# A change to a kernel

A Trainium2 kernel in raw Bass. Each change is traced through the code before it is run; then its result is given, and at the end why.

## The inputs

From the reference program:

~~~python
kernel_name = 'mk_adj_resnorm_d1_adj_r2_20b569'
_drawn_inputs = setup_inputs
def setup_inputs(seed: int=0):
    np.random.seed(seed)
    _w = jnp.asarray
    def _rec_inputs():
        import jax
        import jax.numpy as jnp
        _gk = jax.random.key(seed)
        x = 0.0002141 + 1 * jax.random.normal(jax.random.fold_in(_gk, 1), (8192, 128), jnp.float32)
        _a = jax.random.bernoulli(jax.random.fold_in(_gk, 2), 0.000976562, (8192, 8192))
        _a = jnp.logical_or(_a, jnp.swapaxes(_a, -1, -2))
        _a = jnp.logical_or(_a, jnp.eye(8192, dtype=bool))
        adj = _a.astype(jnp.int32)
        return (x, adj)
    x, adj = _rec_inputs()
    def _L0_gnn_setup():
        import jax, jax.numpy as jnp
        import numpy as np
        N, IN_DIM, OUT_DIM, K = (3072, 128, 32, 4)
        NEG_SLOPE = 0.2
        key = jax.random.key(seed)
        k1, k2, k3, k4 = jax.random.split(key, 4)
        h = jax.random.normal(k1, (N, IN_DIM), dtype=jnp.float32)
        adj = jax.random.randint(k2, (N, N), 0, 2, dtype=jnp.int32)
        W = jax.random.normal(k3, (OUT_DIM * K, IN_DIM), dtype=jnp.float32) * (1.414 / np.sqrt(IN_DIM))
        a = jax.random.normal(k4, (K, 2 * OUT_DIM), dtype=jnp.float32) * (1.414 / np.sqrt(OUT_DIM))
        return {'h': h, 'adj': adj, 'W': W, 'a': a}
    _L0_gnn_all = _L0_gnn_setup()
    _L0_gnn_in = {k: v for k, v in _L0_gnn_all.items() if k in ('W', 'a')}
    del _L0_gnn_all
    return {'x': x, 'adj': adj, 'L0_gnn_W': _L0_gnn_in['W'], 'L0_gnn_a': _L0_gnn_in['a']}
def setup_inputs(seed=0):
    import zlib
    import numpy as np
    out = dict(_drawn_inputs(seed))
    spreads = {}
    factors = {}
    for name, (base, spread) in spreads.items():
        noise = np.random.default_rng([zlib.crc32(name.encode()), seed]).standard_normal(out[name].shape)
        drawn = base * np.exp(spread * noise) if base else spread * noise
        out[name] = jnp.asarray(drawn.astype(out[name].dtype))
    for name, factor in factors.items():
        out[name] = (out[name] * factor).astype(out[name].dtype)
    return out
~~~

## The kernel

This version passes the check below.

~~~python
from contextlib import ExitStack
import concourse.bass as bass
from concourse import mybir
def gat_layernorm(nc, x, adj, W, a, out):
    fp32, bf16, fp16, i32 = mybir.dt.float32, mybir.dt.bfloat16, mybir.dt.float16, mybir.dt.int32
    u8, i8, fp8 = mybir.dt.uint8, mybir.dt.int8, mybir.dt.float8e4
    ALU = mybir.AluOpType
    ACT = mybir.ActivationFunctionType
    AX = mybir.AxisListType
    P = 128
    N, D_IN = x.shape
    HEADS, D_OUT = a.shape[0], a.shape[1] // 2
    D_ALL = HEADS * D_OUT
    SLOPE, EPS = 0.2, 1e-5
    STEEP = 2.0 ** 40
    EXPONENT_BITS = 0x7F800000
    TINY = 1e-37
    ONES = 0x01010101
    U, E = 2, 2
    IB = U * E
    ROWS = IB * P
    GROUPS = N // ROWS
    QUADS = N // ROWS
    JB = N // P
    XT = N // ROWS
    NA = 4
    N8 = 2
    NS = 4
    NL = 2
    WORDS = ROWS * IB // 4
    HC = D_OUT + 1
    BP, FP = 3, 2
    BC, FC = BP * HC, FP * HC
    CH = BC + FC
    CHUNKS = IB * HEADS
    PER_BANK = 512 // CH
    BANKS = -(-CHUNKS // PER_BANK)
    USED = PER_BANK * CH
    PC = D_ALL + 2 * HEADS
    TJ = 512 // (HEADS * HC)
    UNITS = -(-JB // TJ)
    NU = BANKS // 2
    NX = 4
    DVE_TILES = [(3, 3), (2, 3)]
    POOL_TILES = [(3, 2), (2, 2), (1, 2), (3, 1), (2, 1)]
    ACT_TILES = [(n, h) for n in range(IB) for h in range(HEADS) if (n, h) not in DVE_TILES + POOL_TILES]
    ctx = ExitStack()
    with ctx:
        def sb(name, shape, dt):
            return ctx.enter_context(nc.sbuf_tensor(name, shape, dt))
        def sem(name):
            return ctx.enter_context(nc.semaphore(name))
        G_words = sb("G", [P, JB, HEADS * BC], bf16)
        G = G_words[:, :, :].rearrange("p j (h s c) -> p j h s c", h=HEADS, s=BP)
        F = sb("F", [P, JB, HEADS, FP, HC], fp16)
        s_all = sb("s_all", [P, 2, HEADS, ROWS], fp32)
        adj_t = sb("adj_t", [P, NA, IB, ROWS], i32)
        edge = sb("edge", [P, N8, IB, ROWS], i8)
        step = sb("step", [P, NS, HEADS, WORDS], i32)
        rest = sb("rest", [P, NL, HEADS, WORDS], i32)
        xr = sb("xr", [P, 2, IB, D_IN], fp32)
        res, y = xr[:, 0], xr[:, 1]
        edge16 = edge[:, :, :, :].bitcast(bf16)
        step_u8, step_f8, rest_f8 = (
            t[:, :, :, :].bitcast(dt).rearrange("p n h (u i e) -> p n h u i e", u=U, e=E)
            for t, dt in ((step, u8), (step, fp8), (rest, fp8)))
        S_words = step[:, :, :, :].rearrange("p n h w -> p (n h w)").bitcast(fp32)
        w_sb, identf, proj = S_words[:, 0:D_IN], S_words[:, D_IN:D_IN + P], S_words[:, D_IN + P:D_IN + P + PC]
        a_blk = sb("a_blk", [P, 2 * HEADS], fp32)
        identb = sb("identb", [P, P], bf16)
        zeros = sb("zeros", [P, 2], bf16)
        a_col = sb("a_col", [P, 2], fp32)
        sd = sb("sd", [P, 2, JB, HEADS], fp32)
        d_steep, d_neg = sd[:, 0], sd[:, 1]
        x_sb = adj_t[:, :, :, :].rearrange("p n b r -> p (n b r)").bitcast(fp32).rearrange(
            "p (t b f) -> p t b f", t=XT, b=IB)
        Bv, Fv = (s_all[:, 1, h, 0:JB * HEADS].rearrange("p (j h) -> p j h", h=HEADS) for h in range(2))
        alpha = sb("alpha", [P, JB, HEADS], fp32)
        beta = sb("beta", [P, JB, HEADS], fp32)
        d_part = sb("d_part", [P, HEADS], fp32)
        d_max = sb("d_max", [P, HEADS], fp32)
        wh_part = sb("wh_part", [P, 2 * XT], fp32)
        wh_big = sb("wh_big", [P, 2], fp32)
        sigma = sb("sigma", [P, 2], fp32)
        late = sb("late", [P, CHUNKS * CH], fp32)
        xT = late[:, 0:NX * ROWS].rearrange("p (n r) -> p n r", n=NX)
        zs = late[:, 0:JB * HEADS].rearrange("p (j h) -> p j h", h=HEADS)
        left = late[:, JB * HEADS:JB * HEADS + NU * TJ * HEADS * HC].rearrange("p (n j h c) -> p n j h c", n=NU, h=HEADS, c=HC)
        s_rows = late[:, NX * ROWS:NX * ROWS + 2 * P].rearrange("p (n r) -> p n r", n=2)
        acc_sb = late[:, :].rearrange("p (k c) -> p k c", c=CH)
        rden = sb("rden", [P, IB, HEADS], fp32)
        stats = sb("stats", [P, IB, 6], fp32)
        mv = sb("mv", [P, IB, 2], fp32)
        rstd = sb("rstd", [P, IB], fp32)
        eps_t = sb("eps_t", [P, 1], fp32)
        shift = sb("shift", [P, IB], fp32)
        half_t = sb("half_t", [P, IB], fp32)
        Wh = G_words[:, :, :].bitcast(fp32)[:, :, 0:HEADS * HC].rearrange("p j (h c) -> p j h c", h=HEADS)
        bank = [ctx.enter_context(nc.psum_tensor(f"bank{n}", [P, 512], fp32)) for n in range(8)]
        acc, tr = bank[0:BANKS], bank[BANKS:8]
        wide_G, wide_F = ([acc[2 * n + k][:, 0:TJ * HEADS * HC].rearrange("p (j h c) -> p j h c", h=HEADS, c=HC)
                           for n in range(NU)] for k in range(2))
        edgeT16 = [t[:, :].bitcast(bf16).rearrange("p (u i) -> p u i", u=U) for t in tr]
        edgeT8 = [t[:, :].bitcast(i8).rearrange("p (u i e) -> p u i e", u=U, e=E) for t in tr]
        edgeT = [t[:, :].bitcast(i32).unsqueeze(1).to_broadcast([P, HEADS, WORDS]) for t in tr]
        sT = nc.dram_tensor("sT_scratch", [HEADS, N], fp32, kind="Internal").ap()
        x_v = x.rearrange("(t u p e) f -> t p u e f", u=U, p=P, e=E)
        o_v = out.rearrange("(t u p e) f -> t p u e f", u=U, p=P, e=E)
        adj_v = adj.rearrange("(g u p e) (q n) -> g q p u e n", u=U, p=P, e=E, n=ROWS)
        sT_v = sT.rearrange("h (t n) -> t h n", n=ROWS)
        sT_rows = sT.rearrange("h (n j p) -> n j h p", n=2, p=P)
        def blocks(t):
            return t.rearrange("p (u e) f -> p u e f", u=U)
        consts_set = sem("consts_set")
        w_loaded = sem("w_loaded")
        a_set = sem("a_set")
        x_loaded = [sem(f"x_loaded{n}") for n in range(XT)]
        xT_psum = sem("xT_psum")
        xT_copied = sem("xT_copied")
        wT_psum = sem("wT_psum")
        proj_set = sem("proj_set")
        wh_psum = sem("wh_psum")
        wh_copied = sem("wh_copied")
        sT_psum = sem("sT_psum")
        s_copied = sem("s_copied")
        s_stored = sem("s_stored")
        s_loaded = [sem(f"s_loaded{n}") for n in range(2)]
        d_part_set = sem("d_part_set")
        d_max_set = sem("d_max_set")
        args_set = sem("args_set")
        d_set = sem("d_set")
        exps_set = sem("exps_set")
        wide_set = sem("wide_set")
        G0_set = sem("G0_set")
        F0_set = sem("F0_set")
        left_set = sem("left_set")
        G1_set = sem("G1_set")
        G2_set = sem("G2_set")
        f_set = sem("f_set")
        adj_loaded = [sem(f"adj_loaded{n}") for n in range(NA)]
        edge_set = sem("edge_set")
        transposed = sem("transposed")
        act_compared = sem("act_compared")
        pool_compared = sem("pool_compared")
        dve_compared = sem("dve_compared")
        step_set = sem("step_set")
        rest_set = sem("rest_set")
        rest_done = sem("rest_done")
        acc_done = sem("acc_done")
        acc_act = sem("acc_act")
        res_loaded = sem("res_loaded")
        var_set = sem("var_set")
        low_set = sem("low_set")
        top_set = sem("top_set")
        rden_set = sem("rden_set")
        sum_set = sem("sum_set")
        rstd_set = sem("rstd_set")
        shift_set = sem("shift_set")
        y_set = sem("y_set")
        stored = sem("stored")
        dve_chain = sem("dve_chain")
        def chunks_of(b):
            return min(PER_BANK, CHUNKS - b * PER_BANK)
        def quad_no(g, q):
            return g * QUADS + q
        def unit(m):
            return slice(m * TJ, min(m * TJ + TJ, JB))
        def at(eng, n):
            return n if isinstance(n, int) else eng.snap(n)
        block = ctx.enter_context(nc.Block())
        LEAD = 4
        CLOSING = (2, 3, 4, 5, 6, 7, 9, 10)
        S_QUADS = (6, 8, 10, 12)
        SCALED = 15
        def done(n):
            return n + LEAD
        @block.sync
        def _(sync):
            sync.sem_inc(stored, 16 * LEAD)
            sync.dma_start(w_sb, W[:, :]).then_inc(w_loaded, 16)
            for side in range(2):
                sync.dma_start(a_col[:, side:side + 1], a[:, side * D_OUT:(side + 1) * D_OUT].rearrange("h (c o) -> h c o", o=1)
                               ).then_inc(w_loaded, 16)
            for t in range(XT):
                sync.dma_start(blocks(x_sb[:, t]), x_v[t]).then_inc(x_loaded[t], 16)
            def load_s(g, n, h):
                src = sT_v[g, h:h + 1].unsqueeze(0).to_broadcast([P, 1, ROWS])
                sync.dma_start(s_all[:, n, h:h + 1], src).then_inc(s_loaded[n], 16)
            def load_adj(g, q):
                k = quad_no(g, q)
                if k < NA:
                    sync.wait_ge(xT_psum, (k + 1) * XT // NA)
                else:
                    sync.wait_ge(edge_set, k - NA + 1)
                for u in range(U):
                    sync.dma_start(adj_t[:, q % NA, u * E:(u + 1) * E], adj_v[g, q, :, u]).then_inc(adj_loaded[q % NA], 16)
            def store_rows(g):
                sync.wait_ge(y_set, done(g + 1))
                sync.dma_start(o_v[g], blocks(y)).then_inc(stored, 16)
            def load_rows(g):
                sync.dma_start(blocks(res), x_v[g]).then_inc(res_loaded, 16)
            for g in range(GROUPS):
                for q in range(QUADS):
                    load_adj(g, q)
                    if g == 0 and q + 1 == NA:
                        for n in range(2):
                            sync.wait_ge(s_copied, n + 1)
                            sync.dma_start(sT_rows[n], s_rows[:, n]).then_inc(s_stored, 16)
                        sync.wait_ge(s_stored, 32)
                        for h in range(HEADS):
                            load_s(0, 0, h)
                    if q == 4 and g > 0:
                        if g > 1:
                            store_rows(g - 2)
                        load_rows(g - 1)
                    if q in S_QUADS and g + 1 < GROUPS:
                        if g == 0:
                            sync.wait_ge(wide_set, UNITS)
                        else:
                            sync.wait_ge(rest_done, quad_no(g, 0))
                        load_s(g + 1, (g + 1) % 2, S_QUADS.index(q))
            store_rows(GROUPS - 2)
            load_rows(GROUPS - 1)
            store_rows(GROUPS - 1)
            sync.wait_ge(stored, 16 * done(GROUPS))
        @block.gpsimd
        def _(pool):
            nc.gpsimd.memset(a_blk[:, :], 0.0)
            nc.gpsimd.memset(zeros[:, :], 0.0)
            nc.gpsimd.memset(eps_t[:, :], EPS)
            nc.gpsimd.memset(half_t[:, :], -0.5)
            nc.gpsimd.memset(Wh[:, :, :, D_OUT], 1.0)
            nc.gpsimd.memset(identb[:, :], 0.0)
            nc.gpsimd.memset(identf, 0.0).then_inc(consts_set, 1)
            pool.wait_ge(consts_set, 1)
            nc.gpsimd.affine_select(out=identb[:, :], in_=identb[:, :], compare_op=ALU.not_equal, fill=1.0,
                                    base=0, pattern=[[-1, P]], channel_multiplier=1).then_inc(consts_set, 1)
            nc.gpsimd.affine_select(out=identf, in_=identf, compare_op=ALU.not_equal, fill=1.0,
                                    base=0, pattern=[[-1, P]], channel_multiplier=1).then_inc(consts_set, 1)
            def take_edges(k):
                pool.wait_ge(adj_loaded[k % NA], 16 * U * (k // NA + 1))
                if k >= N8:
                    pool.wait_ge(transposed, k - N8 + 1)
                nc.gpsimd.tensor_scalar(edge[:, k % N8], adj_t[:, k % NA], 1.0, -1.0, ALU.min, ALU.max).then_inc(edge_set, 1)
            def close(g, part):
                top, low = acc_sb[:, :, 0:HC], acc_sb[:, :, BC:BC + HC]
                def per_row(v, width):
                    return v.rearrange("p b h -> p (b h)").unsqueeze(2).to_broadcast([P, CHUNKS, width])
                rows = slice(g * IB, (g + 1) * IB)
                if part == 0:
                    pool.wait_ge(acc_act, done((g + 2) * BANKS))
                    nc.gpsimd.tensor_tensor(low, low, acc_sb[:, :, BC + HC:CH], ALU.add).then_inc(low_set, 1)
                elif part == 1:
                    nc.gpsimd.tensor_tensor(top, top, acc_sb[:, :, HC:2 * HC], ALU.add).then_inc(top_set, 1)
                elif part == 2:
                    pool.wait_ge(low_set, 2 * g + 1)
                    nc.gpsimd.tensor_tensor(low, low, per_row(beta[:, rows, :], HC), ALU.mult).then_inc(low_set, 1)
                elif part == 3:
                    pool.wait_ge(top_set, 4 * g + 1)
                    nc.gpsimd.tensor_tensor(top, top, acc_sb[:, :, 2 * HC:BC], ALU.add).then_inc(top_set, 1)
                elif part == 4:
                    pool.wait_ge(top_set, 4 * g + 2)
                    nc.gpsimd.tensor_tensor(top, top, per_row(alpha[:, rows, :], HC), ALU.mult).then_inc(top_set, 1)
                elif part == 5:
                    pool.wait_ge(top_set, 4 * g + 3)
                    pool.wait_ge(low_set, 2 * g + 2)
                    nc.gpsimd.tensor_tensor(top, top, low, ALU.add).then_inc(top_set, 1)
                elif part == 6:
                    pool.wait_ge(rden_set, g + 1)
                    pool.wait_ge(stored, 16 * done(g))
                    nc.gpsimd.tensor_tensor(y.rearrange("p b (h c) -> p (b h) c", h=HEADS), top[:, :, 0:D_OUT],
                                            per_row(rden[:, :, :], D_OUT), ALU.mult).then_inc(sum_set, 1)
                else:
                    pool.wait_ge(sum_set, 2 * g + 1)
                    pool.wait_ge(res_loaded, 16 * g + 16)
                    nc.gpsimd.tensor_tensor(y, y, res, ALU.add).then_inc(sum_set, 1)
            def inverse_deviation(g):
                pool.wait_ge(var_set, done(g + 1))
                nc.gpsimd.tensor_tensor(rstd[:, :], mv[:, :, 1], half_t[:, :], ALU.pow).then_inc(rstd_set, 1)
            for k in range(N8):
                take_edges(k)
            pool.wait_ge(d_part_set, 1)
            nc.gpsimd.partition_all_reduce(d_max[:, :], d_part[:, :], P, bass.bass_isa.ReduceOp.max).then_inc(d_max_set, 1)
            pool.wait_ge(d_part_set, 2)
            nc.gpsimd.partition_all_reduce(wh_big[:, 1:2], wh_big[:, 0:1], P, bass.bass_isa.ReduceOp.max).then_inc(d_max_set, 1)
            for m in range(UNITS):
                pool.wait_ge(G1_set, m + 1)
                blk = unit(m)
                nc.gpsimd.tensor_tensor(G[:, blk, :, 2, :], left[:, m % NU, 0:blk.stop - blk.start], G[:, blk, :, 1, :],
                                        ALU.subtract).then_inc(G2_set, 1)
            pool.wait_ge(d_set, 1)
            for g in range(GROUPS):
                if POOL_TILES:
                    pool.wait_ge(s_loaded[g % 2], 16 * HEADS * (g // 2 + 1))
                for q in range(QUADS):
                    k = quad_no(g, q)
                    if POOL_TILES:
                        if k >= NS:
                            pool.wait_ge(rest_done, k - NS + 1)
                        for n, h in POOL_TILES:
                            last = nc.gpsimd.tensor_scalar(step_u8[:, k % NS, h, n // E, :, n % E], s_all[:, g % 2, h],
                                                           STEEP, d_steep[:, q * IB + n, h:h + 1], ALU.mult, ALU.add)
                        last.then_inc(pool_compared, 1)
                    if k + N8 < GROUPS * QUADS:
                        take_edges(k + N8)
                    if q in CLOSING and g > 0:
                        close(g - 1, CLOSING.index(q))
                    if q == 13 and g > 0:
                        inverse_deviation(g - 1)
            for part in range(len(CLOSING)):
                close(GROUPS - 1, part)
            inverse_deviation(GROUPS - 1)
        @block.scalar
        def _(act):
            act.sem_inc(acc_act, BANKS + LEAD)
            act.sem_inc(y_set, LEAD)
            act.wait_ge(consts_set, 1)
            nc.scalar.activation(sigma[:, 0:1], eps_t[:, :], ACT.Exp)
            def copy_x(t):
                act.wait_ge(xT_psum, t + 1)
                if t >= NX:
                    act.wait_ge(wh_psum, t - NX + 1)
                nc.scalar.copy(xT[:, t % NX], tr[t % 2][:, :]).then_inc(xT_copied, 1)
            for t in range(XT):
                copy_x(t)
                if t == 1:
                    act.wait_ge(wT_psum, 1)
                    nc.scalar.copy(proj, acc[BANKS - 1][:, 0:PC]).then_inc(proj_set, 1)
            act.wait_ge(args_set, 1)
            nc.scalar.activation(Fv[:, :, :], Bv[:, :, :], ACT.Exp, scale=SLOPE).then_inc(exps_set, 1)
            act.wait_ge(exps_set, 1)
            nc.scalar.activation(Bv[:, :, :], Bv[:, :, :], ACT.Exp).then_inc(exps_set, 1)
            for n in range(2):
                act.wait_ge(sT_psum, n + 1)
                nc.scalar.copy(s_rows[:, n], tr[n][:, 0:P]).then_inc(s_copied, 1)
            act.wait_ge(args_set, 2)
            nc.scalar.activation(alpha[:, :, :], alpha[:, :, :], ACT.Exp)
            nc.scalar.activation(beta[:, :, :], beta[:, :, :], ACT.Exp).then_inc(exps_set, 1)
            def second_part(m):
                act.wait_ge(left_set, m + 1)
                blk = unit(m)
                nc.scalar.copy(G[:, blk, :, 1, :], left[:, m % NU, 0:blk.stop - blk.start]).then_inc(G1_set, 1)
            for m in range(UNITS):
                act.wait_ge(wide_set, m + 1)
                blk = unit(m)
                n = blk.stop - blk.start
                nc.scalar.copy(G[:, blk, :, 0, :], wide_G[m % NU][:, 0:n]).then_inc(G0_set, 1)
                nc.scalar.copy(F[:, blk, :, 0, :], wide_F[m % NU][:, 0:n]).then_inc(F0_set, 1)
                if m > 0:
                    second_part(m - 1)
            second_part(UNITS - 1)
            def take_sums(g):
                act.wait_ge(var_set, done(g))
                for b in range(BANKS):
                    n_ch = chunks_of(b)
                    act.wait_ge(acc_done, at(act, g * BANKS + b + 1))
                    nc.scalar.copy(late[:, b * USED:b * USED + n_ch * CH], acc[b][:, 0:n_ch * CH]).then_inc(acc_act, 1)
            def normalise(g):
                act.wait_ge(shift_set, g + 1)
                for b in range(IB):
                    last = nc.scalar.activation(y[:, b], y[:, b], ACT.Identity, scale=rstd[:, b:b + 1],
                                                bias=shift[:, b:b + 1])
                last.then_inc(y_set, 1)
            def group(g, n, first=False):
                act.wait_ge(s_loaded[n], 8 * HEADS * (g + 2 - n))
                for q in range(QUADS):
                    if not first or q >= NS:
                        act.wait_ge(rest_done, at(act, quad_no(g, q) - NS + 1))
                    for b, h in ACT_TILES:
                        last = nc.scalar.activation(step_u8[:, q % NS, h, b // E, :, b % E], s_all[:, n, h], ACT.Sigmoid,
                                                    scale=STEEP, bias=d_steep[:, q * IB + b, h:h + 1])
                    last.then_inc(act_compared, 1)
                    if q == 1 and not first:
                        take_sums(g - 1)
                    if q == SCALED and not first:
                        normalise(g - 1)
            act.wait_ge(d_set, 1)
            group(0, 0, first=True)
            with act.Fori(0, GROUPS // 2 - 1) as u:
                g = 2 * u + 1
                group(g, 1)
                group(g + 1, 0)
            group(GROUPS - 1, 1)
            take_sums(GROUPS - 1)
            normalise(GROUPS - 1)
        @block.vector
        def _(dve):
            links = [0]
            def link(ins):
                links[0] += 1
                ins.then_inc(dve_chain, 1)
                return links[0]
            dve.sem_inc(var_set, LEAD)
            dve.wait_ge(consts_set, 1)
            dve.wait_ge(w_loaded, 48)
            for h in range(HEADS):
                rows = slice(h * D_OUT, (h + 1) * D_OUT)
                last = nc.vector.tensor_copy(a_blk[rows, :].rearrange("p (s h) -> p s h", s=2)[:, :, h], a_col[rows, :])
            last.then_inc(a_set, 1)
            for t in range(XT):
                dve.wait_ge(wh_psum, t + 1)
                for half in range(2):
                    src = acc[2 * (t % NU) + half][:, 0:2 * PC].rearrange("p (b c) -> p b c", b=2)
                    nc.vector.tensor_copy(Wh[:, t * IB + 2 * half:t * IB + 2 * half + 2, :, 0:D_OUT],
                                          src[:, :, 0:D_ALL].rearrange("p b (h c) -> p b h c", h=HEADS))
                    nc.vector.tensor_reduce(wh_part[:, 2 * t + half:2 * t + half + 1], src[:, :, 0:D_ALL], AX.XY,
                                            ALU.max, apply_absolute_value=True)
                    last = nc.vector.tensor_copy(sd[:, :, t * IB + 2 * half:t * IB + 2 * half + 2, :],
                                                 src[:, :, D_ALL:PC].rearrange("p b (s h) -> p s b h", s=2))
                last.then_inc(wh_copied, 1)
            dve.wait_ge(wh_copied, XT)
            s_c, d_c = sd[:, 0], sd[:, 1]
            dve.wait_ge(dve_chain, link(nc.vector.tensor_reduce(wh_big[:, 0:1], wh_part[:, :], AX.X, ALU.max)))
            nc.vector.tensor_reduce(d_part[:, :], d_c.rearrange("p j h -> p h j"), AX.X, ALU.max).then_inc(d_part_set, 1)
            nc.vector.tensor_scalar(wh_big[:, 0:1], wh_big[:, 0:1], 1.0, None, ALU.max).then_inc(d_part_set, 1)
            dve.wait_ge(d_max_set, 1)
            D_b = d_max[:, :].unsqueeze(1).to_broadcast([P, JB, HEADS])
            nc.vector.tensor_tensor(Bv[:, :, :], d_c, D_b, ALU.subtract).then_inc(args_set, 1)
            dve.wait_ge(dve_chain, link(nc.vector.tensor_tensor(alpha[:, :, :], s_c, D_b, ALU.add)))
            dve.wait_ge(dve_chain, link(nc.vector.scalar_tensor_tensor(
                beta[:, :, :], alpha[:, :, :], SLOPE, alpha[:, :, :], ALU.mult, ALU.max)))
            dve.wait_ge(dve_chain, link(nc.vector.tensor_tensor(zs, alpha[:, :, :], beta[:, :, :], ALU.subtract)))
            nc.vector.scalar_tensor_tensor(beta[:, :, :], alpha[:, :, :], SLOPE, beta[:, :, :], ALU.mult, ALU.subtract)
            dve.wait_ge(d_max_set, 2)
            dve.wait_ge(dve_chain, link(nc.vector.tensor_scalar(
                sigma[:, 0:1].bitcast(i32), wh_big[:, 1:2].bitcast(i32), EXPONENT_BITS, None, ALU.bitwise_and)))
            nc.vector.tensor_copy(alpha[:, :, :], zs).then_inc(args_set, 1)
            dve.wait_ge(dve_chain, link(nc.vector.tensor_scalar(sigma[:, 1:2], sigma[:, 0:1], 2.0 ** -14, None, ALU.mult)))
            dve.wait_ge(dve_chain, link(nc.vector.reciprocal(sigma[:, 0:1], sigma[:, 1:2])))
            dve.wait_ge(exps_set, 1)
            dve.wait_ge(dve_chain, link(nc.vector.tensor_scalar(Fv[:, :, :], Fv[:, :, :], sigma[:, 0:1], None, ALU.mult)))
            dve.wait_ge(exps_set, 2)
            def weigh(m):
                blk = unit(m)
                n = blk.stop - blk.start
                for v, to, freed in ((Bv, wide_G, G0_set), (Fv, wide_F, F0_set)):
                    if m >= NU:
                        dve.wait_ge(freed, m - NU + 1)
                        dve.wait_ge(left_set if freed is G0_set else f_set, m - NU + 1)
                    last = nc.vector.tensor_tensor(to[m % NU][:, 0:n], Wh[:, blk],
                                                   v[:, blk, :].unsqueeze(3).to_broadcast([P, n, HEADS, HC]), ALU.mult)
                last.then_inc(wide_set, 1)
            def leave(m):
                blk = unit(m)
                n = blk.stop - blk.start
                dve.wait_ge(G0_set, m + 1)
                if m >= NU:
                    dve.wait_ge(G2_set, m - NU + 1)
                nc.vector.tensor_tensor(left[:, m % NU, 0:n], wide_G[m % NU][:, 0:n], G[:, blk, :, 0, :],
                                        ALU.subtract).then_inc(left_set, 1)
                dve.wait_ge(F0_set, m + 1)
                nc.vector.tensor_tensor(F[:, blk, :, 1, :], wide_F[m % NU][:, 0:n], F[:, blk, :, 0, :],
                                        ALU.subtract).then_inc(f_set, 1)
            for m in range(UNITS):
                weigh(m)
                if m > 0:
                    leave(m - 1)
                if m == 1:
                    dve.wait_ge(sT_psum, 2)
                    dve.wait_ge(dve_chain, link(nc.vector.tensor_scalar(d_steep, d_neg, STEEP, None, ALU.mult)))
                    nc.vector.tensor_scalar(d_neg, d_neg, -1.0, None, ALU.mult).then_inc(d_set, 1)
                if m == 2:
                    dve.wait_ge(exps_set, 3)
                    nc.vector.tensor_scalar(beta[:, :, :], beta[:, :, :], sigma[:, 1:2], None, ALU.mult)
            leave(UNITS - 1)
            def compare(g, q, n):
                if q == 0:
                    dve.wait_ge(s_loaded[n], 8 * HEADS * (g + 2 - n))
                dve.wait_ge(transposed, at(dve, quad_no(g, q) + 1))
                for b, h in DVE_TILES:
                    last = nc.vector.scalar_tensor_tensor(step_u8[:, q % NS, h, b // E, :, b % E], s_all[:, n, h],
                                                          d_neg[:, q * IB + b, h:h + 1], edgeT8[q % 2][:, b // E, :, b % E],
                                                          ALU.is_ge, ALU.logical_and)
                last.then_inc(dve_compared, 1)
            def take_step(g, q):
                nth = at(dve, quad_no(g, q) + 1)
                dve.wait_ge(dve_compared, nth)
                dve.wait_ge(act_compared, nth)
                dve.wait_ge(pool_compared, nth)
                for part in ((slice(HEADS - 1, HEADS), slice(0, WORDS // U)), (slice(0, HEADS - 1), slice(0, WORDS))):
                    last = nc.vector.scalar_tensor_tensor(step[:, q % NS, part[0], part[1]], edgeT[q % 2][:, part[0], part[1]],
                                                          ONES, step[:, q % NS, part[0], part[1]],
                                                          ALU.bitwise_and, ALU.bitwise_and)
                last.then_inc(step_set, 1)
            def take_rest(g, q, waits=True):
                nth = at(dve, quad_no(g, q) + 1)
                dve.wait_ge(step_set, nth)
                if waits:
                    dve.wait_ge(rest_done, at(dve, quad_no(g, q) - NL + 1))
                nc.vector.scalar_tensor_tensor(rest[:, q % NL], step[:, q % NS], ONES, edgeT[q % 2],
                                               ALU.bitwise_xor, ALU.bitwise_and).then_inc(rest_set, 1)
            CHAIN0, CHAIN_STEP = links[0], 3
            def finish(g):
                got = [0]
                def then(ins):
                    got[0] += 1
                    ins.then_inc(dve_chain, 1)
                def wait_last():
                    dve.wait_ge(dve_chain, CHAIN0 + g * CHAIN_STEP + got[0])
                top = acc_sb[:, :, 0:HC]
                dve.wait_ge(top_set, 4 * g + 4)
                then(nc.vector.tensor_scalar(rden[:, :, :], top[:, :, D_OUT].rearrange("p (b h) -> p b h", h=HEADS),
                                             TINY, None, ALU.max))
                wait_last()
                nc.vector.reciprocal(rden[:, :, :], rden[:, :, :]).then_inc(rden_set, 1)
                for _ in range(3):
                    yield
                dve.wait_ge(sum_set, 2 * g + 2)
                for b in range(IB):
                    last = nc.vector.bn_stats(stats[:, b], y[:, b])
                then(last)
                wait_last()
                yield
                for b in range(IB):
                    last = nc.vector.bn_aggr(mv[:, b], stats[:, b])
                last.then_inc(dve_chain, 1)
                got[0] += 1
                wait_last()
                nc.vector.tensor_scalar(mv[:, :, 1], mv[:, :, 1], EPS, None, ALU.add).then_inc(var_set, 1)
                assert got[0] == CHAIN_STEP
                for _ in range(1):
                    yield
                dve.wait_ge(rstd_set, g + 1)
                nc.vector.scalar_tensor_tensor(shift[:, :], mv[:, :, 0], -1.0, rstd[:, :], ALU.mult, ALU.mult
                                               ).then_inc(shift_set, 1)
            def group(g, n, first=False, last=False):
                closing = iter(()) if first else finish(g - 1)
                for q in range(QUADS):
                    take_step(g, q)
                    if q + 1 < QUADS:
                        compare(g, q + 1, n)
                    elif not last:
                        compare(g + 1, 0, 1 - n)
                    take_rest(g, q, waits=not first or q >= NL)
                    if q >= 8:
                        next(closing, None)
                for _ in closing:
                    pass
            compare(0, 0, 0)
            group(0, 0, first=True)
            with dve.Fori(0, GROUPS // 2 - 1) as u:
                g = 2 * u + 1
                group(g, 1)
                group(g + 1, 0)
            group(GROUPS - 1, 1, last=True)
            for _ in finish(GROUPS - 1):
                pass
        @block.tensor
        def _(pe):
            pe.wait_ge(consts_set, 3)
            def transpose_x(t):
                pe.wait_ge(x_loaded[t], 16)
                if t > 1:
                    pe.wait_ge(xT_copied, t - 1)
                for b in range(IB):
                    last = nc.tensor.transpose(tr[t % 2][:, b * P:(b + 1) * P], x_sb[:, t, b], identf)
                last.then_inc(xT_psum, 1)
            def project(t):
                pe.wait_ge(xT_copied, t + 1)
                if t >= NU:
                    pe.wait_ge(wh_copied, t - NU + 1)
                for b in range(IB):
                    last = nc.tensor.matmul(acc[2 * (t % NU) + b // 2][:, (b % 2) * PC:(b % 2 + 1) * PC],
                                            xT[:, t % NX, b * P:(b + 1) * P], proj, start=True, stop=True)
                last.then_inc(wh_psum, 1)
            transpose_x(0)
            transpose_x(1)
            pe.wait_ge(a_set, 1)
            pe.wait_ge(w_loaded, 48)
            nc.tensor.transpose(acc[BANKS - 1][:, 0:P], w_sb, identf)
            nc.tensor.matmul(acc[BANKS - 1][:, P:PC], w_sb, a_blk[:, :], start=True, stop=True).then_inc(wT_psum, 1)
            pe.wait_ge(proj_set, 1)
            for t in range(XT):
                project(t)
                if t + 2 < XT:
                    transpose_x(t + 2)
            pe.wait_ge(wh_copied, XT)
            pe.wait_ge(xT_copied, XT)
            for n in range(2):
                nc.tensor.transpose(tr[n][:, 0:P], sd[:, 0, n * JB // 2:(n + 1) * JB // 2, :].rearrange("p j h -> p (j h)"), identf
                                    ).then_inc(sT_psum, 1)
            def transpose_edges(q):
                for u in range(U):
                    for b in range(IB):
                        last = nc.tensor.transpose(edgeT16[q % 2][:, u, b * P:(b + 1) * P],
                                                   edge16[:, q % N8, b, u * P:(u + 1) * P], identb[:, :])
                last.then_inc(transposed, 1)
            def add_quad(q, matrix, values, width, first, before=None, after=None):
                for k in range(BANKS):
                    if before is not None:
                        before(k)
                    for c in range(k * PER_BANK, k * PER_BANK + chunks_of(k)):
                        b, h = c // HEADS, c % HEADS
                        col = c % PER_BANK * CH + first
                        for n in range(IB):
                            last = nc.tensor.matmul(acc[k][:, col:col + width],
                                                    matrix[:, h, n // E, b * P:(b + 1) * P, n % E],
                                                    values[:, q * IB + n, h].rearrange("p s c -> p (s c)"),
                                                    start=False, stop=False, skip_group_check=True)
                    if after is not None:
                        after(k)
                return last
            def open_bank(g, k):
                pe.wait_ge(acc_act, done(g * BANKS + k + 1))
                nc.tensor.matmul(acc[k][:, USED:USED + 2], identb[:, :], zeros[:, :], start=True, stop=False,
                                 skip_group_check=True)
            def close_bank(k):
                nc.tensor.matmul(acc[k][:, USED:USED + 2], identb[:, :], zeros[:, :], start=False, stop=True,
                                 skip_group_check=True).then_inc(acc_done, 1)
            def group(g):
                for q in range(QUADS):
                    k = quad_no(g, q)
                    pe.wait_ge(step_set, k + 1)
                    add_quad(q, step_f8[:, q % NS], G, BC, 0, before=(lambda b: open_bank(g, b)) if q == 0 else None)
                    pe.wait_ge(rest_set, k + 1)
                    if k + 2 < GROUPS * QUADS:
                        pe.wait_ge(edge_set, k + 3)
                        transpose_edges(q + 2)
                    add_quad(q, rest_f8[:, q % NL], F, FC, BC, after=close_bank if q + 1 == QUADS else None
                             ).then_inc(rest_done, 1)
            pe.wait_ge(s_copied, 2)
            for k in range(2):
                pe.wait_ge(edge_set, k + 1)
                transpose_edges(k)
            pe.wait_ge(G2_set, UNITS)
            pe.wait_ge(f_set, UNITS)
            for g in range(GROUPS):
                group(g)
_INS = ["x", "adj", "L0_gnn_W", "L0_gnn_a"]
def kernel(**inputs):
    import numpy as np
    import concourse.bacc as bacc
    from concourse.bass_utils import run_bass_kernel_spmd
    nc = bacc.Bacc("TRN2", target_bir_lowering=False, num_devices=1)
    arrays, args = {}, []
    for name in _INS:
        v = np.ascontiguousarray(inputs[name])
        arrays[f"in_{name}"] = v
        args.append(nc.dram_tensor(f"in_{name}", v.shape, mybir.dt.from_np(v.dtype), kind="ExternalInput").ap())
    shape = inputs["x"].shape
    args.append(nc.dram_tensor("out", shape, mybir.dt.float32, kind="ExternalOutput").ap())
    gat_layernorm(nc, *args)
    r = run_bass_kernel_spmd(nc, [arrays], core_ids=[0])
    return r.results[0]["out"]
~~~

## The check

Each version is built for the chip and then run in the instruction-level simulator with its race detector on. The run must end, and the outputs must be finite and agree with the reference within bounds. A version can fail by a data race, a semaphore race, a deadlock, NaN or inf, wrong values, a read of memory that it has not written, or a refusal by the build. The simulator fills memory that was never written with NaN and refuses most reads of bytes that still belong to an earlier tile.

## Change 1, to the kernel above

~~~diff
--- before.py
+++ after.py
@@ -87,7 +87,7 @@
         zs = late[:, 0:JB * HEADS].rearrange("p (j h) -> p j h", h=HEADS)
         left = late[:, JB * HEADS:JB * HEADS + NU * TJ * HEADS * HC].rearrange("p (n j h c) -> p n j h c", n=NU, h=HEADS, c=HC)
         s_rows = late[:, NX * ROWS:NX * ROWS + 2 * P].rearrange("p (n r) -> p n r", n=2)
-        acc_sb = late[:, :].rearrange("p (k c) -> p k c", c=CH)
+        top_sums, low_sums = (late[:, n * CHUNKS * HC:(n + 1) * CHUNKS * HC].rearrange("p (k c) -> p k c", c=HC) for n in range(2))
         rden = sb("rden", [P, IB, HEADS], fp32)
         stats = sb("stats", [P, IB, 6], fp32)
         mv = sb("mv", [P, IB, 2], fp32)
@@ -147,7 +147,7 @@
         rest_set = sem("rest_set")
         rest_done = sem("rest_done")
         acc_done = sem("acc_done")
-        acc_act = sem("acc_act")
+        acc_taken = sem("acc_taken")
         res_loaded = sem("res_loaded")
         var_set = sem("var_set")
         low_set = sem("low_set")
@@ -169,7 +169,7 @@
             return n if isinstance(n, int) else eng.snap(n)
         block = ctx.enter_context(nc.Block())
         LEAD = 4
-        CLOSING = (2, 3, 4, 5, 6, 7, 9, 10)
+        CLOSING = (2, 3, 4, 9, 10)
         S_QUADS = (6, 8, 10, 12)
         SCALED = 15
         def done(n):
@@ -243,29 +243,20 @@
                     pool.wait_ge(transposed, k - N8 + 1)
                 nc.gpsimd.tensor_scalar(edge[:, k % N8], adj_t[:, k % NA], 1.0, -1.0, ALU.min, ALU.max).then_inc(edge_set, 1)
             def close(g, part):
-                top, low = acc_sb[:, :, 0:HC], acc_sb[:, :, BC:BC + HC]
+                top, low = top_sums, low_sums
                 def per_row(v, width):
                     return v.rearrange("p b h -> p (b h)").unsqueeze(2).to_broadcast([P, CHUNKS, width])
                 rows = slice(g * IB, (g + 1) * IB)
                 if part == 0:
-                    pool.wait_ge(acc_act, done((g + 2) * BANKS))
-                    nc.gpsimd.tensor_tensor(low, low, acc_sb[:, :, BC + HC:CH], ALU.add).then_inc(low_set, 1)
+                    pool.wait_ge(acc_taken, done((g + 2) * BANKS))
+                    nc.gpsimd.tensor_tensor(low, low, per_row(beta[:, rows, :], HC), ALU.mult).then_inc(low_set, 1)
                 elif part == 1:
-                    nc.gpsimd.tensor_tensor(top, top, acc_sb[:, :, HC:2 * HC], ALU.add).then_inc(top_set, 1)
+                    nc.gpsimd.tensor_tensor(top, top, per_row(alpha[:, rows, :], HC), ALU.mult).then_inc(top_set, 1)
                 elif part == 2:
-                    pool.wait_ge(low_set, 2 * g + 1)
-                    nc.gpsimd.tensor_tensor(low, low, per_row(beta[:, rows, :], HC), ALU.mult).then_inc(low_set, 1)
+                    pool.wait_ge(top_set, 2 * g + 1)
+                    pool.wait_ge(low_set, g + 1)
+                    nc.gpsimd.tensor_tensor(top, top, low, ALU.add).then_inc(top_set, 1)
                 elif part == 3:
-                    pool.wait_ge(top_set, 4 * g + 1)
-                    nc.gpsimd.tensor_tensor(top, top, acc_sb[:, :, 2 * HC:BC], ALU.add).then_inc(top_set, 1)
-                elif part == 4:
-                    pool.wait_ge(top_set, 4 * g + 2)
-                    nc.gpsimd.tensor_tensor(top, top, per_row(alpha[:, rows, :], HC), ALU.mult).then_inc(top_set, 1)
-                elif part == 5:
-                    pool.wait_ge(top_set, 4 * g + 3)
-                    pool.wait_ge(low_set, 2 * g + 2)
-                    nc.gpsimd.tensor_tensor(top, top, low, ALU.add).then_inc(top_set, 1)
-                elif part == 6:
                     pool.wait_ge(rden_set, g + 1)
                     pool.wait_ge(stored, 16 * done(g))
                     nc.gpsimd.tensor_tensor(y.rearrange("p b (h c) -> p (b h) c", h=HEADS), top[:, :, 0:D_OUT],
@@ -312,7 +303,6 @@
             inverse_deviation(GROUPS - 1)
         @block.scalar
         def _(act):
-            act.sem_inc(acc_act, BANKS + LEAD)
             act.sem_inc(y_set, LEAD)
             act.wait_ge(consts_set, 1)
             nc.scalar.activation(sigma[:, 0:1], eps_t[:, :], ACT.Exp)
@@ -349,12 +339,6 @@
                 if m > 0:
                     second_part(m - 1)
             second_part(UNITS - 1)
-            def take_sums(g):
-                act.wait_ge(var_set, done(g))
-                for b in range(BANKS):
-                    n_ch = chunks_of(b)
-                    act.wait_ge(acc_done, at(act, g * BANKS + b + 1))
-                    nc.scalar.copy(late[:, b * USED:b * USED + n_ch * CH], acc[b][:, 0:n_ch * CH]).then_inc(acc_act, 1)
             def normalise(g):
                 act.wait_ge(shift_set, g + 1)
                 for b in range(IB):
@@ -370,8 +354,6 @@
                         last = nc.scalar.activation(step_u8[:, q % NS, h, b // E, :, b % E], s_all[:, n, h], ACT.Sigmoid,
                                                     scale=STEEP, bias=d_steep[:, q * IB + b, h:h + 1])
                     last.then_inc(act_compared, 1)
-                    if q == 1 and not first:
-                        take_sums(g - 1)
                     if q == SCALED and not first:
                         normalise(g - 1)
             act.wait_ge(d_set, 1)
@@ -381,7 +363,6 @@
                 group(g, 1)
                 group(g + 1, 0)
             group(GROUPS - 1, 1)
-            take_sums(GROUPS - 1)
             normalise(GROUPS - 1)
         @block.vector
         def _(dve):
@@ -391,6 +372,7 @@
                 ins.then_inc(dve_chain, 1)
                 return links[0]
             dve.sem_inc(var_set, LEAD)
+            dve.sem_inc(acc_taken, BANKS + LEAD)
             dve.wait_ge(consts_set, 1)
             dve.wait_ge(w_loaded, 48)
             for h in range(HEADS):
@@ -489,6 +471,15 @@
                     dve.wait_ge(rest_done, at(dve, quad_no(g, q) - NL + 1))
                 nc.vector.scalar_tensor_tensor(rest[:, q % NL], step[:, q % NS], ONES, edgeT[q % 2],
                                                ALU.bitwise_xor, ALU.bitwise_and).then_inc(rest_set, 1)
+            def take_sums(g):
+                for b in range(BANKS):
+                    n_ch = chunks_of(b)
+                    sums = acc[b][:, 0:n_ch * CH].rearrange("p (k c) -> p k c", c=CH)
+                    top, low = (t[:, b * PER_BANK:b * PER_BANK + n_ch] for t in (top_sums, low_sums))
+                    dve.wait_ge(acc_done, at(dve, g * BANKS + b + 1))
+                    for to, part in ((top, sums[:, :, 0:BC]), (low, sums[:, :, BC:CH])):
+                        last = nc.vector.tensor_reduce(to, part.rearrange("p k (s c) -> p k c s", c=HC), AX.X, ALU.add)
+                    last.then_inc(acc_taken, 1)
             CHAIN0, CHAIN_STEP = links[0], 3
             def finish(g):
                 got = [0]
@@ -497,9 +488,8 @@
                     ins.then_inc(dve_chain, 1)
                 def wait_last():
                     dve.wait_ge(dve_chain, CHAIN0 + g * CHAIN_STEP + got[0])
-                top = acc_sb[:, :, 0:HC]
-                dve.wait_ge(top_set, 4 * g + 4)
-                then(nc.vector.tensor_scalar(rden[:, :, :], top[:, :, D_OUT].rearrange("p (b h) -> p b h", h=HEADS),
+                dve.wait_ge(top_set, 2 * g + 2)
+                then(nc.vector.tensor_scalar(rden[:, :, :], top_sums[:, :, D_OUT].rearrange("p (b h) -> p b h", h=HEADS),
                                              TINY, None, ALU.max))
                 wait_last()
                 nc.vector.reciprocal(rden[:, :, :], rden[:, :, :]).then_inc(rden_set, 1)
@@ -527,6 +517,8 @@
                 closing = iter(()) if first else finish(g - 1)
                 for q in range(QUADS):
                     take_step(g, q)
+                    if q == 0 and not first:
+                        take_sums(g - 1)
                     if q + 1 < QUADS:
                         compare(g, q + 1, n)
                     elif not last:
@@ -543,6 +535,7 @@
                 group(g, 1)
                 group(g + 1, 0)
             group(GROUPS - 1, 1, last=True)
+            take_sums(GROUPS - 1)
             for _ in finish(GROUPS - 1):
                 pass
         @block.tensor
@@ -601,7 +594,7 @@
                         after(k)
                 return last
             def open_bank(g, k):
-                pe.wait_ge(acc_act, done(g * BANKS + k + 1))
+                pe.wait_ge(acc_taken, done(g * BANKS + k + 1))
                 nc.tensor.matmul(acc[k][:, USED:USED + 2], identb[:, :], zeros[:, :], start=True, stop=False,
                                  skip_group_check=True)
             def close_bank(k):
~~~

### Trace

1. The diff, in order.
- Views: `acc_sb` goes; `top_sums`, `low_sums` become views of `late`.
- Semaphore: `acc_act` is renamed `acc_taken`.
- `CLOSING` shrinks from 8 entries to 5.
- Pool `close`: the three partial-sum additions go, parts are renumbered, and `top_set`/`low_set` counts change.
- ACT: the lead increment, `take_sums` and both of its calls go.
- DVE: `sem_inc(acc_taken, BANKS + LEAD)`, a new `take_sums` with two `tensor_reduce` per bank, a new `top_set` count in `finish`, and calls at q == 0 and after the last group.
- PE: `open_bank` waits on `acc_taken`.

2. Constants. HC=33, BC=99, FC=66, CH=165, CHUNKS=16, PER_BANK=3, BANKS=6, USED=495, GROUPS=QUADS=16, UNITS=22. `late` has 2640 floats per partition. `top_sums` is columns 0..528 and `low_sums` 528..1056, disjoint and inside `late`. No space is added.

3. Leftover names. `acc_sb` was used in `close`, in `finish` and nowhere else; every such use is replaced. `acc_act` was used in the lead increment, `close`, the ACT copy and `open_bank`; all four are gone or renamed. `finish` drops its local `top` and reads `top_sums[:, :, D_OUT]` instead. No undefined name remains.

4. Shapes of the reduce. `acc[b][:, 0:n_ch * CH]` becomes [128, n_ch, 165], with n_ch = 3 for banks 0..4 and 1 for bank 5. `sums[:, :, 0:BC]` becomes [128, n_ch, 33, 3] with free steps 165, 1, 33; the low part becomes [128, n_ch, 33, 2]. AX.X reduces the innermost s. The output `t[:, b * 3:b * 3 + n_ch]` is [128, n_ch, 33]; bank 5 gives rows 15:16. The input is one fp32 PSUM tensor and the output fp32 SBUF, starting at partition 0. The Trainium skill's PSUM page lets VectorE read PSUM and bars more than one PSUM tensor input; only one is present. It also bars GpSimd from PSUM, and Pool only touches the SBUF sums.

5. Values. G is laid out s then c, so s=0..2 at offsets 0, 33, 66 are what the old additions summed from `0:HC`, `HC:2*HC`, `2*HC:BC`. The low pair sits at 99 and 132, matching `BC:BC+HC` and `BC+HC:CH`. Chunk order stays c = b*HEADS+h, so `per_row(alpha[:, rows, :], HC)` still lines up. Part 0 multiplies low by beta, part 1 top by alpha, part 2 adds: the same arithmetic.

6. Does `acc_taken` count properly? The lead gives 10. `open_bank(0, k)` waits for k+5, at most 10, so it is met at once. `open_bank(1, 0)` waits for done(7) = 11, the first increment from `take_sums(0)`, and `open_bank(1, 5)` waits for 16. Pool's `close(0, 0)` waits for done(12) = 16 = 10+6. For g=15 it waits for done(102) = 106 = 10+96. All increments come from DVE, and the lead precedes them, so no value can be reached by a different set of increments. `last` is the low reduce; VectorE's queue is strict FIFO per the PSUM page, so the top reduce of that bank precedes it.

7. Bank collision: can PE and DVE meet in one bank? DVE reads bank b after `acc_done` g*6+b+1, attached to the closing matmul of that bank, and matmuls complete in program order. PE's next write to bank b is `open_bank(g+1, b)`, which waits for 6(g+1)+b+5; the count reaches that with bank b's own second reduce, since 10+6g+b+1 = 6g+b+11. During DVE's read PE is in other banks or in `tr`. ACT no longer reads `acc` in the main loop.

8. The removed wait. ACT's copy waited on `var_set` so that Pool had finished with `late`. DVE's new `take_sums(g)` has no such wait. Could it overwrite sums still being read? `take_sums(g)` runs in DVE's group g+1 at q=0. In group g, `finish(g-1)` already waited `dve.wait_ge(sum_set, 2 * g + 2)` in its own index, that is, 2g for group g-1. That increment comes from part 4, which first waited for part 3's increment, and part 3 is the last reader of `top`. The last reader of `low`, part 2, was covered by the `top_set` wait at q=8. DVE's own rden read was followed by `wait_last()`. For the final call, `group(15)` drains its generator, so `finish(14)` has passed these waits. The overwrite is ordered.

9. Older tenants of `late` columns 0..1056 at `take_sums(0)`: xT, zs and part of `left`. xT's PE reads precede `wh_copied`. zs is read by DVE itself, ahead in its queue and behind later chained waits. `left` is read by ACT (`G1_set`) and then Pool (`G2_set`); PE waits `G2_set` UNITS before group 0, and DVE waits `acc_done` after that. `s_rows` begins at 2048, outside the range. Closed by `pe.wait_ge(G2_set, UNITS)`.

10. `top_set` and `low_set`. Each group gives two top increments (parts 1, 2) and one low (part 0). Part 2 waits for 2g+1 and g+1; `finish` waits for 2g+2. For g=0: 1, 1, 2; g=7: 15, 8, 16; g=15: 31, 16, 32. Part 2's increment follows part 1's by its own wait, and the next group's part 1 follows part 2 through the part 3 wait on `rden_set`, which needs DVE's `top_set` wait. Part 3 reads top after `rden_set`, so part 2's write has landed. Part 1 reads top after part 0's `acc_taken` wait in the same queue.

11. Deadlock in group g. DVE issues `take_step(g, 0)`, then waits `acc_done` for group g-1. Those need PE's k=16g-1, whose `rest_set` 16g came from DVE's preceding `take_rest`, and whose `edge_set` 16g+2 comes from Pool's `take_edges(16g+1)` in its iteration 16g-1. That needs `transposed` 16g, given at PE's k=16g-2. None of these needs anything DVE issues after `take_sums`. PE then finds `step_set` 16g+1 already given and opens banks as DVE drains them.

12. Pool in that group reaches part 0 at q=2, after compares for q=0 and 1, so `pool_compared` 16g+1 precedes the wait. Parts 1 and 2 land at q=3, 4; DVE's `top_set` wait is at the end of q=8. Part 3 at q=9 needs `rden_set` from DVE's q=8; part 4 at q=10 feeds DVE's q=11; `inverse_deviation` at q=13 needs `var_set` from q=12. `CLOSING.index(10)` = 4 falls in the else branch, as wanted. The tail: `take_sums(15)`, then Pool parts 0..2, then `finish(15)`. No cycle.

13. ACT without its waits. Its step writes still wait `rest_done`; `normalise` still waits `shift_set`, which follows bn_stats reading y. The removed `var_set` and `acc_done` waits protected only `late` and `acc`, which ACT no longer touches here. `rstd` reuse is ordered through `stored` and `y_set`, not those waits.

14. Loop indices. Inside the DVE loop, `at(dve, g * BANKS + b + 1)` snaps a register expression, the form ACT used; twelve snaps per trip join about 128 others. The `links` count is untouched, so CHAIN0 and the three chain increments per `finish` stand.

15. Weighing. The riskiest new access is DVE overwriting `top_sums` without the old `var_set` wait; `dve.wait_ge(sum_set, 2 * g + 2)` earlier in DVE's own queue closes it. Bank reuse closes by count at `open_bank`. What remains is the builder's acceptance of a three-free-dimension PSUM `tensor_reduce`, which nothing printed opposes. The forecast is a pass.

Verdict before the run: it passes the check (chance of passing: 91 in 100).

### Result

The version passed the check. It also gave the right result on a Trainium2 chip.

## Why change 1 passed

A near version deadlocked:

~~~text
DeadlockException: Deadlock detected!
simulate(): machine quiescent with 51 timeline(s) still parked — deadlock:
  core 0 I-1299: parked on SemWait { wait: SyncWait { sync_type: semaphore, id: 160, ant_name: Some("rden_set"), wait_mode: sem_ge_imm, wait_value: Some(1), wait_reg: None }, receive_overhead_ns: 8 }
  core 0 I-186: parked on SemWait { wait: SyncWait { sync_type: semaphore, id: 146, ant_name: Some("edge_set"), wait_mode: sem_ge_imm, wait_value: Some(26), wait_reg: None }, receive_overhead_ns: 0 }
[cut]
~~~

From that version to this one:

~~~diff
--- before.py
+++ after.py
@@ -170,5 +170,5 @@
         block = ctx.enter_context(nc.Block())
         LEAD = 4
-        CLOSING = (2, 3, 4, 6, 7)
+        CLOSING = (2, 3, 4, 9, 10)
         S_QUADS = (6, 8, 10, 12)
         SCALED = 15
~~~

The place most easily broken is where Pool's blocking `rden_set` wait sits among the work that feeds DVE. `finish` first runs `if q >= 8: next(closing, None)`, so DVE gives `rden_set` only after `take_step`, `compare` and `take_rest` of q=8. `take_step(1, 8)` needs `pool_compared` 25.

With `CLOSING = (2, 3, 4, 9, 10)`, Pool waits in part 3 at q=9. By then it has issued its compares for k=25 (`pool_compared` 26) and `take_edges(27)`, so DVE can reach `rden_set`. Part 4 at q=10 serves DVE's `sum_set` wait at q=11.

The near version put part 3 at q=6. In group 1 (k=22) Pool had given 23 `pool_compared` and, through `take_edges(24)`, 25 `edge_set`, then parked on `rden_set` 1, as the message shows. `take_step(1, 7)` needs `pool_compared` 24, so DVE cannot reach q=8. PE at k=23 then lacks `step_set` 24. The `edge_set` 26 wait is therefore likely sync's, loading k=29 (29-4+1).

The deciding rule, from the code: an in-order Pool wait must come after all Pool work that its producer needs. The simulator confirmed the deadlock; the passing version also ran correctly on a chip.

The trace in hindsight. The forecast was right. Step 12 decided it: DVE's q=8 supplies Pool's q=9, and Pool's q=10 supplies DVE's q=11.

Step 11 is false in "given at PE's k=16g-2": after PE's quad k the count is k+3, so `transposed` 16g comes at k=16g-3. That does not alter the conclusion.

Step 15's open doubt, the builder's acceptance of the PSUM `tensor_reduce`, is settled: it built and gave the right result on the chip.

To carry over. When an in-order engine's closing work is moved to other loop trips, find the trip in which the other engine gives each awaited semaphore, and check that every compare and edge load needed to reach that trip is issued before the wait.
